# A change to a kernel

A Trainium2 kernel in raw Bass. Each change is traced through the code before it is run; then its result is given, and at the end why.

## The inputs

From the reference program:

~~~python
kernel_name = 'mk_adj_preln_d2_adj_r2_a67b18'
~~~

The reference program's inputs, by name, type and shape:

~~~text
x: float32 [4096, 128]
adj: float32 [4096, 4096]
L0_gnn_embed: float32 [128, 128]
L0_gnn_layer: float32 [256, 128]
L0_gnn_embed_bias: float32 [128]
L0_gnn_layer_bias: float32 [128]
L1_gnn_beta1: float32 [1]
L1_gnn_beta2: float32 [1]
~~~

## The kernel

This version passes the check below. Parts that the changes do not touch are left out, as marked.

~~~python
import numpy as np
import concourse.bass as bass
import concourse.mybir as mybir
from collections import namedtuple
from contextlib import ExitStack
def build(nc, x, adj, adj_t, embed, layer, embed_bias, layer_bias, beta1, beta2, out):
    f32, f16, b16, i32 = mybir.dt.float32, mybir.dt.float16, mybir.dt.bfloat16, mybir.dt.int32
    ACT, ALU, AX = mybir.ActivationFunctionType, mybir.AluOpType, mybir.AxisListType
    ts, ds = bass.ts, bass.ds
    N, F = out.shape
    P = 128
    NB = N // P
    CH = 512
    CB = CH // P
    NC = N // CH
    TB = 4
    NT = NB // TB
# ... lines 18 to 21 left out
    AW = 2 * F + 1
    XP = 4
    EPS, MAX_TANH, LN_EPS, NORM_EPS, LEAK = 1e-7, 1.0 - 1e-6, 1e-5, 1e-12, 0.3
    TINY = 1e-30
    FS = 256.0
# ... lines 27 to 39 left out
    with ctx:
        def sb(name, shape, dt=f32):
            return ctx.enter_context(nc.sbuf_tensor(name, shape, dt))
        def sem(name):
            return ctx.enter_context(nc.semaphore(name))
# ... lines 45 to 47 left out
        x_sb = sb("x_sb", [P, NB, F])
# ... lines 49 to 54 left out
        h1_sb = set1[:, NB * F:2 * NB * F].rearrange("p (b f) -> p b f", f=F)
# ... lines 56 to 59 left out
        src = [src0, set1_h[:, 2 * N:2 * N + NB * AW].rearrange("p (b w) -> p b w", w=AW)]
# ... lines 61 to 77 left out
        t1 = sb("t1", [P, CB, F])
        t2 = sb("t2", [P, CB, F])
        t3 = sb("t3", [P, CB, F])
        rows_x, rows_n = ([t, h_all[:, (1 + MR) * HW + j * CB * F:(1 + MR) * HW + (j + 1) * CB * F]
                           .rearrange("p (b f) -> p b f", f=F)] for j, t in ((0, t1[:, :, :]), (1, t3[:, :, :])))
        at_sb = accs[:, :, :].rearrange("p b w -> p (b w)")[:, 0:CH]
        at_sq = accs[:, :, :].rearrange("p b w -> p (b w)")[:, CH:2 * CH]
# ... lines 85 to 88 left out
        lb = sb("lb", [P, F])
        bsq = sb("bsq", [P, F])
        y2 = sb("y2", [P, 2])
# ... lines 92 to 109 left out
        small = sb("small", [P, 16, NB])
        hh = sb("hh", [P, NB])
# ... lines 112 to 114 left out
        stats = sb("stats", [P, NB, 6])
        mean_var = sb("mean_var", [P, NB, 2])
# ... lines 117 to 119 left out
        acc_ps = ctx.enter_context(nc.psum_tensor("acc_ps", [P, CB, 512], f32))
        g_ps = [s_ps[:, i, 0:CH].rearrange("p (b f) -> p b f", f=F) for i in range(2)]
        h1_ps = [s_ps[:, i // 2, ts(i % 2, CH)].rearrange("p (b f) -> p b f", f=F) for i in range(4)]
        gb_ps = acc_ps[:, 0, 0:NB]
        w_ps = s_ps[:, 0, 0:CH].rearrange("p (b f) -> p b f", f=F)
        xt_ps = s_ps[:, 1, 0:CH]
        ht_ps = [acc_ps[:, 2 + i, :] for i in range(2)]
        n_ps = acc_ps[:, 2, 0:CB]
        w_last_ps = acc_ps[:, 3, :].rearrange("p (b f) -> p b f", f=F)
        xt_before_ps = xt_ps
        columns_ps = s_ps[:, 0, ds((SB - 1) * CH, CH)]
        columns = t2[:, :, :].rearrange("p b f -> p (b f)")
        score_ps = s_ps[:, 0, :]
        turn_ps = s_ps[:, 1, :].rearrange("p (b j) -> p b j", b=CB)
        own_ps = acc_ps[:, 0:2, 0:2 * PW]
        mir_ps = acc_ps[:, 2:4, 0:2 * PW]
        sums_all_ps = acc_ps[:, 0, 2 * PW:3 * PW]
        slot_ps = s_ps[:, 0, 0:CH]
        early_ps = acc_ps[:, 1, 0:AW]
# ... lines 139 to 142 left out
        tile_in = [sem(f"tile_in{k}") for k in range(NT)]
        agg_tiles = sem("agg_tiles")
        vec = sem("vec")
        asked = sem("asked")
        told = sem("told")
# ... lines 148 to 161 left out
        at_ready = sem("at_ready")
        w_done = sem("w_done")
        w_read = sem("w_read")
        xn_ready = [sem(f"xn_ready{i}") for i in range(2)]
        xt_done = [sem(f"xt_done{i}") for i in range(2)]
# ... lines 167 to 172 stand in the diff
        ph_done = [sem(f"ph_done{i}") for i in range(2)]
        pl_done = [sem(f"pl_done{i}") for i in range(2)]
        pl_early = sem("pl_early")
        pv_done = [sem(f"pv_done{i}") for i in range(2)]
        acc_out = [sem(f"acc_out{i}") for i in range(2)]
# ... lines 178 to 218 left out
        class Chain:
            def __init__(self, eng, s):
                self.eng, self.s, self.base, self.n = eng, s, 0, 0
            def __call__(self, ins):
                ins.then_inc(self.s, 1)
                self.n += 1
                self.eng.wait_ge(self.s, self.base + self.n)
        Half = namedtuple("Half", "la a b h n off pair row own_tile mir_tile")
        Row = namedtuple("Row", "la a first last")
# ... lines 228 to 238 left out
                        off = off_count[0] if b > a else None
                        off_count[0] += b > a
                        half.append(Half(la, a, b, h, len(half), off, off // 2 if b > a else None, la * NC + a,
                                         own_tile, own_tile + 1))
        NH = len(half)
# ... lines 244 to 250 stand in the diff
        SUMS_AT_OF = {4: (0, 1), 5: (2,), 6: (3,), 7: (4,), 8: (5,), 14: (6,), SUMS_AT: (7,)}
        def tile_wait(eng, q):
            eng.wait_ge(tile_in[q % AR], 16 * (NC + q // AR + 1))
        def at(n):
# ... lines 255 to 261 stand in the diff
        @block.sync
        def _(sp):
            for i in range(XP):
                sp.dma_start(x_sb[:, ts(i, NB // XP), :], x_v[:, ts(i, NB // XP), :]).then_inc(x_in[i], 16)
            def load(k, c):
                sp.dma_start(ring[:, k, :, :], adj_tiles[k, c, :, :, :]).then_inc(tile_in[k], 16)
            for k in range(NT):
                load(k, 0)
            with sp.Fori(1, NC) as c:
                for k in range(NT):
                    sp.wait_ge(agg_tiles, (c - 1) * NT + (k + 1))
                    load(k, c)
            def pair_tiles():
                for q, (k, c, _, _) in enumerate(tile_of):
                    if q < AR:
                        sp.wait_ge(agg_tiles, (NC - 1) * NT + (q + 1))
# ... lines 278 to 285 left out
            def all_tiles():
                for la in range(2):
                    for k in range(NT):
                        if la == 0:
                            sp.wait_ge(agg_tiles, (NC - 1) * NT + (k + 1))
# ... lines 291 to 293 left out
                    with sp.Fori(1, NC) as c:
                        for k in range(NT):
# ... lines 296 to 303 left out
        def _(pool):
# ... lines 305 to 310 left out
            pool.affine_select(out=ident[:, :], in_=ident[:, :], compare_op=ALU.not_equal, fill=1.0,
                               base=0, pattern=[[-1, P]], channel_multiplier=1).then_inc(consts_made, 1)
            pool.wait_ge(consts_made, 6)
            pool.memset(tiny[ds(QP, QP), :], 0.0).then_inc(consts_made, 1)
            pool.wait_ge(consts_made, 7)
            pool.wait_ge(h1_done, NC)
            pool.memset(src[0][:, :, 2 * F:AW], FS).then_inc(consts_made, 1)
            pool.wait_ge(xn_ready[0], NC)
            pool.wait_ge(agg_tiles, NC * NT)
            pool.memset(src[1][:, :, 2 * F:AW], FS).then_inc(consts_made, 1)
# ... lines 321 to 333 left out
            with pool.Fori(0, NC) as c:
                pool.wait_ge(out_ready, c + 1)
                pool.dma_start(out_v[:, ds(c * CB, CB), :], x_sb[:, ds(c * CB, CB), :]).then_inc(stored, 16)
            pool.wait_ge(stored, 16 * NC)
        @block.tensor
        def _(pe):
# ... lines 340 to 369 left out
            def layer_product(w_ps):
# ... lines 371 to 375 left out
                last.then_inc(w_done, 1)
# ... lines 377 to 380 left out
            def aggregate(c, parity, prev, prev2):
                agg = acc_ps[:, parity, :]
                for k in range(NT):
                    pe.wait_ge(tile_in[k], 16 * c + 16)
                    if prev2 and k == 0:
                        pe.wait_ge(at_ready, c - 1)
# ... lines 387 to 392 left out
                    last.then_inc(agg_tiles, 1)
                    if prev and k == 0:
                        pe.wait_ge(at_ready, c)
                        wait(pe, w_read, c - 1)
                        layer_product(w_ps)
                    if prev2 and k == 3:
                        pe.wait_ge(xn_ready[0], c - 1)
# ... lines 400 to 411 left out
            def last_products():
                pe.wait_ge(at_ready, NC)
                layer_product(w_last_ps)
            def before_last_columns():
                pe.wait_ge(xn_ready[0], NC - 1)
# ... lines 417 to 461 left out
            def chunk(la, c, first):
# ... lines 463 to 474 left out
                elif la == 0:
                    pe.wait_ge(xn_ready[1], c)
# ... lines 477 to 483 left out
            def shifted_attention(la):
                if la == 0:
# ... lines 486 to 488 left out
                    pe.wait_ge(xn_ready[0], NC)
# ... lines 490 to 499 left out
                if la == 0:
# ... lines 501 to 503 left out
                    pe.wait_ge(xn_ready[1], NC)
# ... lines 505 to 531 left out
            def mirrored_sum(x):
                pe.wait_ge(mir_made, x.off + 1)
                wait(pe, flushed, x.pair)
                if x.off == 0:
                    pe.wait_ge(w_read, NC)
# ... lines 537 to 584 left out
            def columns_turned(n):
                la, c = turned_at[n]
                rows = rows_n[c % 2] if la else t3
                pe.wait_ge(xn_ready[la], c + 1)
# ... lines 589 to 613 left out
            pe.wait_ge(w_read, NC - 1)
# ... lines 615 to 623 left out
        def _(act):
# ... lines 625 to 627 left out
            for dst, s in ((w1[:, F:2 * F], layer[0:F, :]), (w2[:, :], layer[F:2 * F, :]),
                           (lb[:, :], layer_bias.rearrange("(a f) -> a f", a=1).to_broadcast([P, F])),
# ... lines 630 to 632 left out
            asks = [0, 0]
            def on(func, dst, s, **kw):
                asks[1] += 1
                act.wait_ge(asked, asks[0] + asks[1])
                nc.scalar.activation(dst, s, func, **kw).then_inc(told, 1)
            def log_terms(z, plus, minus):
                on(ACT.Ln, plus, z, bias=1.0)
                on(ACT.Ln, minus, z, bias=1.0, scale=-1.0)
            def sm(i, w):
                return small[:, i, 0:w]
            def relu(r):
                act.wait_ge(xs_ready, r + 1)
                nc.scalar.activation(h_sb[:, ts(r, CB), :], scr_b[:, ts(r, CB), :], ACT.Relu).then_inc(h_ready, 1)
            def g_out(r):
                act.wait_ge(g_done, r + 1)
                for b in range(CB):
                    q = r * CB + b
                    nc.scalar.activation(h1_sb[:, q, :], g_ps[r % 2][:, b, :], ACT.Square,
                                         accum_out=small[:, 10, q:q + 1])
                nc.scalar.activation(scr_a[:, ts(r, CB), :], g_ps[r % 2], ACT.Copy).then_inc(g_copied, 1)
            def h1_out(r):
# ... lines 654 to 656 left out
                nc.scalar.activation(h1_sb[:, ts(r, CB), :], h1_ps[r % 4], ACT.Copy).then_inc(h1_copied, 1)
            relu(0)
            for r in range(NC):
# ... lines 660 to 662 left out
                nc.scalar.activation(ht_sb[:, ds(r * CH, CH)], ht_ps[r % 2], ACT.Copy).then_inc(ht_copied, 1)
# ... lines 664 to 666 left out
            log_terms(sm(4, NB), sm(5, NB), sm(6, NB))
            on(ACT.Tanh, sm(5, NB), sm(4, NB))
            for r in range(NC // 2):
                h1_out(r)
            log_terms(sm(4, NB), sm(5, NB), sm(6, NB))
            for r in range(NC // 2, NC):
                h1_out(r)
            start = asks[1]
# ... lines 675 to 682 stand in the diff
                else:
# ... lines 684 to 709 stand in the diff
                turn(c2 * 2, 0, False)
                turn(c2 * 2 + 1, 1, False)
            turn(NC - 2, 0, False)
            asks_gnn = start + NC * ASKS_CHUNK
            def exps(la, c, t):
                act.wait_ge(clamped[la], c * NS + (t + 1))
                nc.scalar.activation(e_ring[:, t % ER, :], e_ring[:, t % ER, :], ACT.Exp,
                                     bias=p_log[:, 0:1]).then_inc(exp_done[la], 1)
            def p_hi(la, c, t):
                act.wait_ge(mask_done[la], c * NS + (t + 1))
                wait(act, pv_done[la], c * NS + (t + 1 - LAG))
                nc.scalar.activation(ph_ring[:, t % LAG, :], m_ring[:, t % LAG, :], ACT.Copy)\
                    .then_inc(ph_done[la], 1)
            def sums_leave(la, c):
                act.wait_ge(pv_done[la], c * NS + NS)
                nc.scalar.activation(sums_in, acc_ps[:, :, 0:PW], ACT.Copy).then_inc(acc_out[la], 1)
            def ask_of(la, c, n):
                act.wait_ge(asked, c * ASKS_ROWS[la] + (asks_la[la] + n + 1))
            def averages(la, c):
                ask_of(la, c, 0)
                for b in range(CB):
                    last = nc.scalar.activation(t1[:, b, :], sums_in[:, b, 0:F], ACT.Copy, scale=small[:, 0, b:b + 1])
                last.then_inc(told, 1)
            def squares(c):
                ask_of(0, c, 1)
                for b in range(CB):
                    last = nc.scalar.activation(t2[:, b, :], t1[:, b, :], ACT.Square,
                                                accum_out=small[:, 2, b:b + 1])
                last.then_inc(told, 1)
            def rows_hi(c):
                nc.scalar.activation(src[1][:, ds(c * CB, CB), F:2 * F], t1[:, :, :], ACT.Copy, scale=FS)\
                    .then_inc(told, 1)
            def normalised(c):
                ask_of(0, c, 2)
                for b in range(CB):
                    last = nc.scalar.activation(t3[:, b, :], t1[:, b, :], ACT.Copy, scale=small[:, 1, b:b + 1])
                last.then_inc(xn_ready[1], 1)
            def column_sums_leave(la, part, ps):
                act.wait_ge(sums_done[la], part + 1)
                nc.scalar.activation(col_sums[:, part, :], ps, ACT.Copy).then_inc(sums_out[la], 1)
            def chunk(la, c, first):
                for t in range(NS):
                    if la == 0 and not first and t == NS - 1:
                        split_columns(1, c - 1, slot_ps)
                    exps(la, c, t)
                    if la == 0 and not first and t == NS - 3:
                        normalised(c - 1)
                    if not first and t == LAG - 2:
# ... lines 758 to 760 left out
                    elif not first:
                        p_hi(la, c - 1, NS - 1)
                    if not first and t == LAG:
                        averages(la, c - 1)
                    if la == 0 and not first and t == LAG + 4:
# ... lines 766 to 770 left out
            def shifted_attention(la):
# ... lines 772 to 781 left out
                if la == 0:
                    squares(NC - 1)
# ... lines 784 to 786 left out
                    split_columns(1, NC - 1, slot_ps)
            def raise_scores(x):
                act.wait_ge(scored, x.n + 1)
                wait(act, own_added, x.n + 1 - VR)
                nc.scalar.activation(values[x.n % VR], score_ps, ACT.Exp, bias=beta_bias[:, x.la:x.la + 1],
                                     scale=beta_scale[:, x.la:x.la + 1]).then_inc(raised, 1)
            def high_halves(x):
# ... lines 794 to 798 left out
                nc.scalar.activation(halves(words[x.n % WR])[:, WORD_HI, :], values[x.n % VR], ACT.Copy)\
                    .then_inc(hi_made, 1)
            def first_flush(x):
# ... lines 802 to 804 left out
                nc.scalar.activation(mirror_sums[:, ds(x.b * CB, CB), :].rearrange("p (k b) w -> p k (b w)", k=2),
                                     mir_ps, ACT.Copy).then_inc(flushed, 1)
            def first_total(i):
                act.wait_ge(row_summed, i + 1)
                wait(act, inverse_made, i)
                nc.scalar.activation(sums_in.rearrange("p (k b) w -> p k (b w)", k=2), own_ps, ACT.Copy)\
                    .then_inc(total_made, 1)
            def row_averages(i):
                act.wait_ge(inverse_made, i + 1)
                for b in range(CB):
                    last = nc.scalar.activation(rows_x[i % 2][:, b, :], sums_in[:, b, 0:F], ACT.Copy,
                                                scale=fin[:, i % 2, 0, b:b + 1])
                last.then_inc(averaged, 1)
            def row_squares(i):
                act.wait_ge(leaked, i + 1)
                wait(act, xt_done[1], i - 1)
                for b in range(CB):
                    last = nc.scalar.activation(rows_n[i % 2][:, b, :], rows_x[i % 2][:, b, :], ACT.Square,
                                                accum_out=fin[:, i % 2, 1, b:b + 1])
                last.then_inc(squared, 1)
                nc.scalar.activation(src[1][:, ds(i * CB, CB), F:2 * F], rows_x[i % 2], ACT.Copy, scale=FS)\
                    .then_inc(src_hi, 1)
            def row_normalised(i):
                act.wait_ge(scale_made, i + 1)
                for b in range(CB):
                    last = nc.scalar.activation(rows_n[i % 2][:, b, :], rows_x[i % 2][:, b, :], ACT.Copy,
                                                scale=fin[:, i % 2, 2, b:b + 1])
                last.then_inc(xn_ready[1], 1)
            def columns_leave(n):
                la, c = turned_at[n]
                act.wait_ge(xt_done[la], c + 1)
                if la:
                    wait(act, xt_lo[1], c)
                nc.scalar.activation(columns, columns_ps, ACT.Copy).then_inc(columns_out, 1)
            def columns_high(n):
                la, c = turned_at[n]
                act.wait_ge(columns_out, columns_before[n] + 1)
                nc.scalar.activation(xt[la][:, 0, ds(c * CH, CH)], columns, ACT.Copy).then_inc(xt_hi[la], 1)
            def slot(n):
                if n % LAYER == SUMS_AT + 1:
                    la = n // LAYER
# ... lines 846 to 848 left out
                    nc.scalar.activation(sums_all, sums_all_ps, ACT.Copy).then_inc(sums_copied, 1)
                    act.wait_ge(sums_copied, la + 1)
                    nc.scalar.activation(sums_parts, sums_all, ACT.Copy).then_inc(sums_split, 1)
# ... lines 852 to 867 left out
                if i is not None and i < NC:
                    row_squares(i)
                i = row_ending.get(n - 9)
                if i is not None and i < NC:
                    row_normalised(i)
# ... lines 873 to 879 stand in the diff
            act.wait_ge(flags, 1)
            with act.If(act.value_load(beta_big[0:1, 0:1]) == 0):
                pairs()
            with act.Else():
                for la in range(2):
                    shifted_attention(la)
        @block.vector
        def _(dve):
            step = Chain(dve, vec)
            answers, asks = [0, 0], [0]
            V = nc.vector
            def ask(ins, n=1):
                ins.then_inc(asked, n)
                asks[0] += n
                dve.wait_ge(asked, answers[0] + asks[0])
            def answered(n=1):
                answers[1] += n
                dve.wait_ge(told, answers[0] + answers[1])
            def sm(i, w):
                return small[:, i, 0:w]
            def total(dst, s):
                step(V.tensor_reduce(dst, s, axis=AX.X, op=ALU.add))
            def inv_sqrt(y, v, t):
                step(V.tensor_scalar(y.bitcast(i32), v.bitcast(i32), 1, None, ALU.logical_shift_right))
                step(V.tensor_scalar(y.bitcast(i32), y.bitcast(i32), -1.0, float(0x5F3759DF), ALU.mult, ALU.add))
                for _ in range(3):
                    step(V.tensor_tensor(t, y, y, ALU.mult))
                    step(V.scalar_tensor_tensor(t, t, -0.5, v, ALU.mult, ALU.mult))
                    step(V.scalar_tensor_tensor(y, t, 1.5, y, ALU.add, ALU.mult))
            def norm(n, rn, squares, eps, w):
                v, t = sm(14, w), sm(15, w)
                step(V.tensor_scalar(v, squares, TINY, None, ALU.max))
                inv_sqrt(rn, v, t)
# ... lines 913 to 919 stand in the diff
                step(V.tensor_scalar(s, u, 1.0 / 13, None, ALU.mult))
# ... lines 921 to 926 stand in the diff
                step(V.tensor_scalar(u, z, SERIES, None, ALU.is_lt))
# ... lines 928 to 939 stand in the diff
                step(V.tensor_tensor(x2, al, al, ALU.mult))
                V.tensor_scalar(xy, xy, 2.0, 1.0, ALU.mult, ALU.add)
                step(V.tensor_tensor(x2, x2, ww, ALU.mult))
                step(V.scalar_tensor_tensor(den, x2, y, xy, ALU.mult, ALU.add))
                step(V.tensor_scalar(den, den, EPS, None, ALU.max))
                V.scalar_tensor_tensor(xy, xy, y, al, ALU.add, ALU.mult)
                step(V.reciprocal(den, den))
                V.tensor_scalar(x2, x2, -1.0, 1.0, ALU.mult, ALU.add)
                step(V.tensor_tensor(xy, xy, den, ALU.mult))
                step(V.tensor_tensor(x2, x2, den, ALU.mult))
            def blocks(r):
                return range(r * CB, (r + 1) * CB)
            for i in range(XP):
                dve.wait_ge(x_in[i], 16)
                for b in range(i * NB // XP, (i + 1) * NB // XP):
                    ins = V.bn_stats(stats[:, b, :], x_sb[:, b, :])
                step(ins)
                V.memset(sm(0, NB), 0.0)
                for b in range(i * NB // XP, (i + 1) * NB // XP):
                    ins = V.bn_aggr(mean_var[:, b, :], stats[:, b, :])
            step(ins)
            step(V.tensor_scalar(sm(0, NB), mean_var[:, :, 1], LN_EPS, None, ALU.add))
            inv_sqrt(sm(1, NB), sm(0, NB), sm(2, NB))
            for r in range(NC):
                for b in blocks(r):
                    ins = V.tensor_scalar(scr_b[:, b, :], x_sb[:, b, :], mean_var[:, b, 0:1], small[:, 1, b:b + 1],
                                          ALU.subtract, ALU.mult)
# ... lines 967 to 969 left out
            V.scalar_tensor_tensor(bsq[:, :], w1[:, 0:F], 1.0, eb[:, :], ALU.mult, ALU.mult,
                                   accum_out=web[:, :]).then_inc(web_made, 1)
            dve.wait_ge(weights_in, 16 * 5)
            for i, b in enumerate((eb, lb)):
                dve.wait_ge(web_made, i + 1)
                V.scalar_tensor_tensor(bsq[:, :], b[:, :], 1.0, b[:, :], ALU.mult, ALU.mult,
                                       accum_out=y2[:, i:i + 1]).then_inc(web_made, 1)
            for b in range(NB):
                ins = V.scalar_tensor_tensor(v_sb[:, b, :], scr_b[:, b, :], 0.0, scr_b[:, b, :],
                                             ALU.max, ALU.mult, accum_out=hh[:, b:b + 1])
            step(ins)
            norm(sm(0, NB), sm(1, NB), hh[:, :], EPS, NB)
            atanh_over(sm(2, NB), sm(0, NB), sm(1, NB), NB)
            dve.wait_ge(g_copied, NC)
            norm(sm(0, NB), sm(1, NB), sm(10, NB), EPS, NB)
            dve.wait_ge(gb_done, 1)
            product_scalars(sm(0, NB), sm(2, NB), gb_ps, sm(10, NB), y2[:, 0:1], NB)
# ... lines 987 to 989 left out
            step(V.tensor_scalar(sm(7, NB), x2, y2[:, 0:1], None, ALU.mult))
            V.tensor_tensor(rr, rr, sm(10, NB), ALU.mult)
            step(V.scalar_tensor_tensor(cross, cross, 2.0, sm(7, NB), ALU.mult, ALU.add))
            step(V.tensor_tensor(cross, cross, x2, ALU.mult))
            step(V.tensor_tensor(rr, rr, cross, ALU.add))
            norm(sm(0, NB), sm(1, NB), rr, EPS, NB)
            atanh_over(sm(2, NB), sm(0, NB), sm(1, NB), NB)
            V.tensor_tensor(xy, xy, sm(2, NB), ALU.mult)
            step(V.tensor_tensor(x2, x2, sm(2, NB), ALU.mult))
            V.tensor_scalar(scr_b[:, 0, :], eb[:, :], small[:, 13, 0:1], None, ALU.mult).then_inc(bias_part, 1)
            for b in range(NB):
                if b + 1 < NB:
                    V.tensor_scalar(scr_b[:, b + 1, :], eb[:, :], small[:, 13, b + 1:b + 2], None, ALU.mult)\
                        .then_inc(bias_part, 1)
                dve.wait_ge(bias_part, b + 1)
                V.scalar_tensor_tensor(v_sb[:, b, :], scr_a[:, b, :], small[:, 12, b:b + 1],
                                       scr_b[:, b, :], ALU.mult, ALU.add).then_inc(v_ready, 1)
            step(V.tensor_scalar(beta_nsign[:, :], beta[:, :], -1.0, None, ALU.mult))
            step(V.tensor_tensor(beta_abs[:, :], beta[:, :], beta_nsign[:, :], ALU.max))
            step(V.tensor_scalar(beta_scale[:, :], beta[:, :], 1.0 / FS ** 2, None, ALU.mult))
            step(V.tensor_scalar(beta_bias[:, :], beta_abs[:, :], -1.0, P_LOG, ALU.mult, ALU.add))
            step(V.tensor_scalar(beta_sign[:, :], beta[:, :], 0.0, None, ALU.is_ge))
            step(V.tensor_scalar(beta_sign[:, :], beta_sign[:, :], 2.0, -1.0, ALU.mult, ALU.add))
            step(V.tensor_scalar(beta_nsign[:, :], beta_sign[:, :], -1.0, None, ALU.mult))
            step(V.tensor_tensor(beta_top[:, :], beta_abs[:, 0:1], beta_abs[:, 1:2], ALU.max))
            V.tensor_scalar(beta_big[:, :], beta_top[:, :], BETA_MAX, None, ALU.is_gt).then_inc(flags, 1)
            assert asks[0] == answers[1]
            start = answers[1]
            steps_start = step.n
            def split_columns(la, c, ps):
# ... lines 1020 to 1027 stand in the diff
                dve.wait_ge(w_done, c + 1)
                norm(sm(4, CB), sm(1, CB), n_ps, EPS, CB)
# ... lines 1030 to 1043 stand in the diff
                                                 accum_out=small[:, 2, CB + b:CB + b + 1])
                step(ins)
                V.tensor_tensor(sm(7, CB), sm(7, CB), n_ps, ALU.mult)
                for b in range(CB):
                    ins = V.scalar_tensor_tensor(t2[:, b, :], t1[:, b, :], 1.0, lb[:, :], ALU.mult, ALU.mult,
                                                 accum_out=small[:, 9, b:b + 1])
                step(ins)
# ... lines 1051 to 1065 stand in the diff
                for b in range(CB):
# ... lines 1067 to 1078 stand in the diff
                step(ins)
                V.tensor_scalar(small[:, 2, 0:CB], mean_var[:, 0:CB, 1], LN_EPS, None, ALU.add)
# ... lines 1081 to 1101 stand in the diff
                step(V.tensor_tensor(sm(0, CB), sm(0, CB), sm(1, CB), ALU.mult))
                step(V.tensor_scalar(sm(0, CB), sm(0, CB), NORM_EPS, None, ALU.max))
                step(V.reciprocal(sm(1, CB), sm(0, CB)))
                for b in range(CB):
# ... lines 1106 to 1121 stand in the diff
                wait(dve, mask_done[la], c * NS + (t + 1 - ER))
                V.tensor_scalar(e_ring[:, t % ER, :], s_ps[:, t % 2, :], beta_scale[:, la:la + 1], 0.0,
                                ALU.mult, ALU.min).then_inc(clamped[la], 1)
            def mask(la, c, t):
                k, half_tile = t * SB // TB, t * SB % TB
                dve.wait_ge(exp_done[la], c * NS + (t + 1))
# ... lines 1128 to 1133 left out
            def p_lo(la, c, t, n=1):
                dve.wait_ge(ph_done[la], c * NS + (t + 1))
                wait(dve, pv_done[la], c * NS + (t + 1 - LAG))
                V.tensor_tensor(pl_ring[:, t % LAG, :], m_ring[:, t % LAG, :], ph_ring[:, t % LAG, :],
                                ALU.subtract).then_inc(pl_done[la], n)
            def averages(la, c):
                step.base, step.n = c * ROWS[la] + steps_la[la], 0
# ... lines 1141 to 1143 left out
                step(V.tensor_scalar(sm(1, CB), den, TINY, None, ALU.max))
                V.reciprocal(sm(0, CB), sm(1, CB)).then_inc(asked, 1)
            def mean_rows(la, c, part):
                if part == 0:
                    dve.wait_ge(told, c * TOLD_ROWS[la] + (told_la[la] + 1))
                for b in range(part * CB // 2, (part + 1) * CB // 2):
                    ins = V.scalar_tensor_tensor(t1[:, b, :], mean_row[:, :], zero[:, b:b + 1], t1[:, b, :],
                                                 ALU.mult, ALU.add)
# ... lines 1152 to 1154 left out
            def leaky(la, c):
                dve.wait_ge(vec, c * ROWS[la] + (steps_la[la] + step.n))
                ins = V.scalar_tensor_tensor(t1[:, :, :], t1[:, :, :], LEAK, t1[:, :, :], ALU.mult, ALU.max)
                if la == 0:
                    ins.then_inc(asked, 1)
                else:
                    step(ins)
                    rows = ds(c * CB, CB)
                    V.tensor_tensor(x_sb[:, rows, :], x_sb[:, rows, :], t1[:, :, :], ALU.add).then_inc(out_ready, 1)
            def rows_lo(c):
                rows = ds(c * CB, CB)
                dve.wait_ge(told, c * TOLD_ROWS[0] + (told_la[0] + 3))
                V.scalar_tensor_tensor(src[1][:, rows, 0:F], t1[:, :, :], FS, src[1][:, rows, F:2 * F],
                                       ALU.mult, ALU.subtract)
            NORM_PARTS = 13
            def norm_part(la_c, i):
                v, y, w = sm(2, CB), sm(1, CB), sm(3, CB)
                if i == 0:
                    dve.wait_ge(told, la_c * TOLD_ROWS[0] + (told_la[0] + 2))
# ... lines 1174 to 1182 left out
                elif i == NORM_PARTS - 1:
                    V.tensor_scalar(y, y, 1.0 / NORM_EPS, FS, ALU.min, ALU.mult).then_inc(asked, 1)
                    return
                elif i % 3 == 0:
                    ins = V.tensor_tensor(w, y, y, ALU.mult)
                elif i % 3 == 1:
                    ins = V.scalar_tensor_tensor(w, w, -0.5, v, ALU.mult, ALU.mult)
                else:
                    ins = V.scalar_tensor_tensor(y, w, 1.5, y, ALU.add, ALU.mult)
# ... lines 1192 to 1197 left out
            def chunk(la, c, first):
                for t in range(NS):
                    between = la == 0 and not first
# ... lines 1201 to 1240 left out
            def row_maxima(la):
                dve.wait_ge(xt_lo[la], NC)
                with dve.Fori(0, NB) as b:
                    dve.wait_ge(rows_in[la], b * 16 + 16)
                    for j in range(NC):
# ... lines 1246 to 1249 left out
                        V.scalar_tensor_tensor(t2[:, :, :].rearrange("p b f -> p (b f)"), s_ps[:, 0, 0:CH],
                                               beta_sign[:, la:la + 1], t1[:, :, :].rearrange("p b f -> p (b f)"),
                                               ALU.mult, ALU.add).then_inc(max_step[la], 1)
# ... lines 1253 to 1256 left out
                    V.tensor_reduce(ext[:, ds(b, 1)], ext8[:, :], axis=AX.X, op=ALU.max).then_inc(rows_used[la], 1)
# ... lines 1258 to 1302 left out
            def flush(x):
# ... lines 1304 to 1306 left out
                V.tensor_tensor(kept, kept, mir_ps, ALU.add).then_inc(flushed, 1)
            def row_total(i):
                r = rows_of[i]
                both = sums_in.rearrange("p (k b) w -> p k (b w)", k=2)
                if r.a:
                    dve.wait_ge(row_summed, i + 1)
                    dve.wait_ge(flushed, half[r.first].la * NP + r.a * NC - r.a * (r.a + 1) // 2)
                    V.tensor_tensor(both, own_ps, mirror_sums[:, ds(r.a * CB, CB), :]
                                    .rearrange("p (k b) w -> p k (b w)", k=2), ALU.add).then_inc(total_made, 1)
                dve.wait_ge(total_made, i + 1)
                V.reciprocal(fin[:, i % 2, 0, :], sums_in[:, :, F]).then_inc(inverse_made, 1)
            def row_leaky(i):
# ... lines 1319 to 1321 left out
                if r.la == 1:
                    dve.wait_ge(leaked, i + 1)
                    q = ds(r.a * CB, CB)
                    V.tensor_tensor(x_sb[:, q, :], x_sb[:, q, :], t, ALU.add).then_inc(out_ready, 1)
            def row_scale(i, part):
# ... lines 1327 to 1342 left out
                else:
                    newton()
                    newton()
                    V.tensor_scalar(y, y, 1.0 / NORM_EPS, FS, ALU.min, ALU.mult).then_inc(scale_made, 1)
            row_steps = [0]
            def low_rows(i):
                q = ds(i * CB, CB)
                dve.wait_ge(src_hi, i + 1)
                V.scalar_tensor_tensor(src[1][:, q, 0:F], rows_x[i % 2], FS, src[1][:, q, F:2 * F],
                                       ALU.mult, ALU.subtract)
            def columns_low(n):
                la, c = turned_at[n]
                dve.wait_ge(xt_hi[la], c + 1)
                V.tensor_tensor(xt[la][:, 1, ds(c * CH, CH)], columns, xt[la][:, 0, ds(c * CH, CH)], ALU.subtract)\
                    .then_inc(xt_lo[la], 1)
            def sums_in_parts(la):
                dve.wait_ge(sums_split, 4 * la + 1)
                tail, last = ds(2 * QP, 2 * QP), ds(3 * QP, QP)
                V.tensor_tensor(sums_left[tail], sums_all[tail], sums_parts[tail, :], ALU.subtract)\
# ... lines 1362 to 1365 left out
                V.tensor_tensor(sums_parts[last, :], sums_left[last], sums_parts[last, :], ALU.subtract)\
# ... lines 1367 to 1391 left out
                    row_scale(i, 0)
                i = row_ending.get(n - 8)
                if i is not None and i < NC:
                    row_scale(i, 1)
                    low_rows(i)
# ... lines 1397 to 1403 stand in the diff
            with dve.If(dve.value_load(beta_big[0:1, 0:1]) == 0):
                pairs()
            with dve.Else():
                for la in range(2):
                    shifted_attention(la)
# ... lines 1409 to 1423 left out
~~~

## The check

Each version is built for the chip and then run in the instruction-level simulator with its race detector on. The run must end, and the outputs must be finite and agree with the reference within bounds. A version can fail by a data race, a semaphore race, a deadlock, NaN or inf, wrong values, a read of memory that it has not written, or a refusal by the build. The simulator fills memory that was never written with NaN and refuses most reads of bytes that still belong to an earlier tile.

## Change 1, to the kernel above

~~~diff
--- before.py
+++ after.py
@@ -167,6 +167,7 @@
         xt_hi = [sem(f"xt_hi{i}") for i in range(2)]
         xt_lo = [sem(f"xt_lo{i}") for i in range(2)]
         columns_out = sem("columns_out")
+        chunk_rows = sem("chunk_rows")
         s_done = [sem(f"s_done{i}") for i in range(2)]
         exp_done = [sem(f"exp_done{i}") for i in range(2)]
         mask_done = [sem(f"mask_done{i}") for i in range(2)]
@@ -244,7 +245,7 @@
         LAYER = NH // 2
         NP = NC * (NC - 1) // 2
         row_ending = {r.last: i for i, r in enumerate(rows_of)}
-        LAST_CHUNK_AT = 12
+        LAST_CHUNK_AT = 11
         turned_at = {LAST_CHUNK_AT: (0, NC - 1), **{rows_of[a].last + 10: (1, a) for a in range(NC)}}
         columns_before = {n: sum(m < n for m in turned_at) for n in turned_at}
         SUMS_AT = 2 * NC - 1
@@ -255,7 +256,7 @@
             return half[n] if 0 <= n < NH else None
         def c_last(c):
             return isinstance(c, int) and c == NC - 1
-        PAUSES = 12
+        PAUSES = 11
         ASKS_CHUNK = 5
         ASKS_ROWS = (3, 1)
         block = ctx.enter_context(nc.Block())
@@ -675,8 +676,7 @@
             def split_columns(la, c, ps):
                 act.wait_ge(xt_done[la], c + 1)
                 nc.scalar.activation(xt[la][:, 0, ds(c * CH, CH)], ps, ACT.Copy).then_inc(xt_hi[la], 1)
-            def gnn_chunk(c, parity, first, pause=None):
-                pause = pause or (lambda i: None)
+            def gnn_chunk(c, parity, first):
                 act.wait_ge(agg_tiles, c * NT + NT)
                 if first:
                     act.wait_ge(h1_copied, NC)
@@ -684,26 +684,67 @@
                     act.wait_ge(w_done, c)
                 nc.scalar.activation(at_sq, acc_ps[:, parity, :], ACT.Square)
                 nc.scalar.activation(at_sb, acc_ps[:, parity, :], ACT.Copy).then_inc(at_ready, 1)
-                pause(-1)
                 on(ACT.Tanh, sm(5, CB), sm(4, CB))
                 if c_last(c):
                     split_columns(0, c - 1, xt_before_ps)
-                for i in range(4):
-                    pause(i)
                 log_terms(sm(4, CB), sm(5, CB), sm(6, CB))
-                pause(4)
                 if not first and not c_last(c):
                     split_columns(0, c - 1, xt_ps)
                 on(ACT.Tanh, sm(5, CB), sm(4, CB))
-                for i in (5, 6):
+                on(ACT.Copy, x_sb[:, ds(c * CB, CB), :], t1[:, :, :])
+            def turn(c, parity, first):
+                asks[0], asks[1] = c * ASKS_CHUNK + start, 0
+                gnn_chunk(c, parity, first)
+                assert asks[1] == ASKS_CHUNK
+            def last_chunk(pause):
+                c = NC - 1
+                asks[0], asks[1] = c * ASKS_CHUNK + start, 0
+                rows = ds(c * CB, CB)
+                def asked_for():
+                    asks[1] += 1
+                    act.wait_ge(asked, asks[0] + asks[1])
+                act.wait_ge(agg_tiles, c * NT + NT)
+                act.wait_ge(w_done, c)
+                nc.scalar.activation(at_sq, acc_ps[:, 1, :], ACT.Square)
+                nc.scalar.activation(at_sb, acc_ps[:, 1, :], ACT.Copy).then_inc(at_ready, 1)
+                pause(-1)
+                on(ACT.Tanh, sm(5, CB), sm(4, CB))
+                split_columns(0, c - 1, xt_before_ps)
+                pause(0)
+                pause(1)
+                asked_for()
+                for b in range(CB):
+                    last = nc.scalar.activation(t3[:, b, :], t1[:, b, :], ACT.Square,
+                                                accum_out=small[:, 2, CB + b:CB + b + 1])
+                last.then_inc(told, 1)
+                for i in (2, 3, 4):
                     pause(i)
-                on(ACT.Copy, x_sb[:, ds(c * CB, CB), :], t1[:, :, :])
-                for i in range(7, PAUSES):
+                log_terms(sm(4, CB), sm(5, CB), sm(6, CB))
+                pause(5)
+                on(ACT.Tanh, sm(5, CB), sm(4, CB))
+                for i in (6, 7, 8):
                     pause(i)
-            def turn(c, parity, first, pause=None):
-                asks[0], asks[1] = c * ASKS_CHUNK + start, 0
-                gnn_chunk(c, parity, first, pause)
-                assert asks[1] == ASKS_CHUNK
+                on(ACT.Copy, x_sb[:, rows, :], t1[:, :, :])
+                asked_for()
+                for b in range(CB):
+                    nc.scalar.activation(t2[:, b, :], t1[:, b, :], ACT.Relu,
+                                         bias=small[:, 3, b:b + 1]).then_inc(chunk_rows, 1)
+                for b in range(CB):
+                    act.wait_ge(chunk_rows, b + 1)
+                    last = nc.scalar.activation(t3[:, b, :], t2[:, b, :], ACT.Square,
+                                                accum_out=small[:, 2, CB + b:CB + b + 1])
+                last.then_inc(told, 1)
+                pause(9)
+                asked_for()
+                for b in range(CB):
+                    last = nc.scalar.activation(t2[:, b, :], t2[:, b, :], ACT.Copy, scale=small[:, 1, b:b + 1])
+                last.then_inc(chunk_rows, 1)
+                act.wait_ge(chunk_rows, CB + 1)
+                nc.scalar.activation(src[0][:, rows, F:2 * F], t2[:, :, :], ACT.Copy, scale=FS).then_inc(told, 1)
+                for b in range(CB):
+                    last = nc.scalar.activation(t3[:, b, :], t2[:, b, :], ACT.Copy, scale=small[:, 9, b:b + 1])
+                last.then_inc(xn_ready[0], 1)
+                pause(10)
             turn(0, 0, True)
             turn(1, 1, False)
             with act.Fori(1, NC // 2 - 1) as c2:
@@ -873,7 +914,7 @@
             def between(i):
                 slot(i + 1)
             def pairs():
-                turn(NC - 1, 1, False, between)
+                last_chunk(between)
                 for n in range(PAUSES + 1, NH + 4):
                     slot(n)
             asks_la = [asks_gnn, asks_gnn + NC * ASKS_ROWS[0]]
@@ -913,7 +954,7 @@
                 V.tensor_tensor(n, rn, v, ALU.mult)
                 step(V.tensor_scalar(rn, rn, 1.0 / eps, None, ALU.min))
                 step(V.tensor_scalar(n, n, eps, None, ALU.max))
-            def atanh_over(c, n, rn, w):
+            def atanh_over(c, n, rn, w, meanwhile=None):
                 z, lp, lm, u, s = (sm(i, w) for i in (4, 5, 6, 7, 8))
                 ask(V.tensor_scalar(z, n, MAX_TANH, None, ALU.min), 2)
                 step(V.tensor_tensor(u, z, z, ALU.mult))
@@ -921,6 +962,8 @@
                 for k in (11, 9, 7, 5, 3):
                     step(V.scalar_tensor_tensor(s, s, 1.0 / k, u, ALU.add, ALU.mult))
                 step(V.scalar_tensor_tensor(s, s, 1.0, z, ALU.add, ALU.mult))
+                if meanwhile:
+                    meanwhile()
                 answered(2)
                 step(V.tensor_tensor(lp, lp, lm, ALU.subtract))
                 step(V.scalar_tensor_tensor(s, lp, -0.5, s, ALU.mult, ALU.add))
@@ -928,12 +971,14 @@
                 step(V.tensor_tensor(s, s, u, ALU.mult))
                 step(V.scalar_tensor_tensor(s, lp, 0.5, s, ALU.mult, ALU.add))
                 step(V.tensor_tensor(c, s, rn, ALU.mult))
-            def product_scalars(nw, c, gb, ww, y, w):
+            def product_scalars(nw, c, gb, ww, y, w, meanwhile=None):
                 z, th, den, al, xy, x2 = (sm(i, w) for i in (4, 5, 6, 11, 12, 13))
                 step(V.tensor_tensor(z, nw, c, ALU.mult))
                 ask(V.tensor_scalar(z, z, EPS, None, ALU.max))
                 step(V.reciprocal(al, z))
                 step(V.tensor_tensor(al, al, c, ALU.mult))
+                if meanwhile:
+                    meanwhile()
                 answered()
                 step(V.tensor_tensor(al, al, th, ALU.mult))
                 V.tensor_tensor(xy, al, gb, ALU.mult)
@@ -1020,8 +1065,7 @@
                 dve.wait_ge(xt_hi[la], c + 1)
                 V.tensor_tensor(xt[la][:, 1, ds(c * CH, CH)], ps, xt[la][:, 0, ds(c * CH, CH)], ALU.subtract)\
                     .then_inc(xt_lo[la], 1)
-            def gnn_chunk(c, first, pause=None):
-                pause = pause or (lambda i: None)
+            def gnn_chunk(c, first):
                 w_in = w_last_ps if c_last(c) else w_ps
                 rows = ds(c * CB, CB)
                 both, squares = slice(CB, 2 * CB), small[:, 2, 0:2 * CB]
@@ -1030,14 +1074,12 @@
                 ask(V.tensor_copy(sm(4, CB), sm(4, CB)))
                 if c_last(c):
                     split_columns(0, c - 1, xt_before_ps)
-                pause(0)
                 answered()
                 step(V.tensor_tensor(sm(3, CB), sm(5, CB), sm(1, CB), ALU.mult))
                 for b in range(CB):
                     ins = V.scalar_tensor_tensor(t1[:, b, :], w_in[:, b, :], small[:, 3, b:b + 1],
                                                  h1_sb[:, c * CB + b, :], ALU.mult, ALU.add)
                 step(ins)
-                pause(1)
                 V.tensor_tensor(sm(7, CB), sm(3, CB), sm(3, CB), ALU.mult)
                 for b in range(CB):
                     ins = V.scalar_tensor_tensor(t2[:, b, :], t1[:, b, :], 1.0, t1[:, b, :], ALU.mult, ALU.mult,
@@ -1051,15 +1093,11 @@
                 V.tensor_copy(sm(10, CB), small[:, 2, both]).then_inc(w_read, 1)
                 dve.wait_ge(w_read, c + 1)
                 step(V.tensor_tensor(small[:, 2, 0:CB], sm(7, CB), hh[:, rows], ALU.add))
-                pause(2)
                 norm(sm(0, 2 * CB), sm(1, 2 * CB), squares, EPS, 2 * CB)
-                pause(3)
                 atanh_over(sm(2, CB), sm(0, CB), sm(1, CB), CB)
-                pause(4)
                 if not first and not c_last(c):
                     split_columns(0, c - 1, xt_ps)
                 product_scalars(small[:, 0, both], sm(2, CB), sm(9, CB), sm(10, CB), y2[:, 1:2], CB)
-                pause(5)
                 for b in range(CB):
                     ins = V.tensor_scalar(t2[:, b, :], lb[:, :], small[:, 13, b:b + 1], None, ALU.mult)
                 step(ins)
@@ -1067,12 +1105,10 @@
                     ins = V.scalar_tensor_tensor(t1[:, b, :], t1[:, b, :], small[:, 12, b:b + 1], t2[:, b, :],
                                                  ALU.mult, ALU.add)
                 step(ins)
-                pause(6)
                 ask(V.tensor_tensor(t1[:, :, :], x_sb[:, rows, :], t1[:, :, :], ALU.add))
                 for b in range(CB):
                     ins = V.bn_stats(stats[:, b, :], t1[:, b, :])
                 step(ins)
-                pause(7)
                 V.memset(sm(0, CB), 0.0)
                 for b in range(CB):
                     ins = V.bn_aggr(mean_var[:, b, :], stats[:, b, :])
@@ -1081,21 +1117,17 @@
                 for b in range(CB):
                     ins = V.tensor_scalar(t2[:, b, :], t1[:, b, :], mean_var[:, b, 0:1], None, ALU.subtract)
                 step(ins)
-                pause(8)
                 for b in range(CB):
                     ins = V.scalar_tensor_tensor(t3[:, b, :], t2[:, b, :], 0.0, t2[:, b, :], ALU.max, ALU.mult,
                                                  accum_out=small[:, 2, CB + b:CB + b + 1])
                 step(ins)
-                pause(9)
                 step(V.tensor_scalar(squares, squares, TINY, None, ALU.max))
                 inv_sqrt(sm(1, 2 * CB), squares, sm(3, 2 * CB))
-                pause(10)
                 for b in range(CB):
                     ins = V.tensor_scalar(t2[:, b, :], t2[:, b, :], 0.0, small[:, 1, b:b + 1], ALU.max, ALU.mult)
                 step(ins)
                 V.tensor_tensor(sm(0, CB), small[:, 1, both], small[:, 2, both], ALU.mult)
                 step(V.tensor_scalar(src[0][:, rows, F:2 * F], t2[:, :, :], FS, None, ALU.mult))
-                pause(11)
                 answered()
                 step(V.scalar_tensor_tensor(src[0][:, rows, 0:F], t2[:, :, :], FS, src[0][:, rows, F:2 * F],
                                             ALU.mult, ALU.subtract))
@@ -1106,16 +1138,83 @@
                     ins = V.tensor_scalar(t3[:, b, :], t2[:, b, :], small[:, 1, b:b + 1], FS, ALU.mult, ALU.mult)
                 ins.then_inc(xn_ready[0], 1)
             STEPS = 82
-            def gnn_turn(c, first, pause=None):
+            def gnn_turn(c, first):
                 step.base, step.n = c * STEPS + steps_start, 0
                 answers[0], answers[1], asks[0] = c * ASKS_CHUNK + start, 0, 0
-                gnn_chunk(c, first, pause)
+                gnn_chunk(c, first)
                 assert step.n == STEPS and answers[1] == ASKS_CHUNK, (step.n, answers[1])
             gnn_turn(0, True)
             with dve.Fori(1, NC - 1) as c:
                 gnn_turn(c, False)
             steps_gnn = steps_start + NC * STEPS
             asks_gnn = start + NC * ASKS_CHUNK
+            def last_chunk(pause):
+                c = NC - 1
+                step.base, step.n = c * STEPS + steps_start, 0
+                answers[0], answers[1], asks[0] = c * ASKS_CHUNK + start, 0, 0
+                rows = ds(c * CB, CB)
+                both, squares = slice(CB, 2 * CB), small[:, 2, 0:2 * CB]
+                dve.wait_ge(w_done, c + 1)
+                norm(sm(4, CB), sm(1, CB), n_ps, EPS, CB)
+                ask(V.tensor_copy(sm(4, CB), sm(4, CB)))
+                split_columns(0, c - 1, xt_before_ps)
+                pause(0)
+                answered()
+                step(V.tensor_tensor(sm(3, CB), sm(5, CB), sm(1, CB), ALU.mult))
+                for b in range(CB):
+                    ins = V.scalar_tensor_tensor(t1[:, b, :], w_last_ps[:, b, :], small[:, 3, b:b + 1],
+                                                 h1_sb[:, c * CB + b, :], ALU.mult, ALU.add)
+                ask(ins)
+                V.tensor_tensor(sm(7, CB), sm(3, CB), sm(3, CB), ALU.mult)
+                pause(1)
+                for b in range(CB):
+                    ins = V.scalar_tensor_tensor(t2[:, b, :], t1[:, b, :], 1.0, lb[:, :], ALU.mult, ALU.mult,
+                                                 accum_out=small[:, 9, b:b + 1])
+                step(ins)
+                V.tensor_tensor(sm(7, CB), sm(7, CB), n_ps, ALU.mult).then_inc(w_read, 1)
+                dve.wait_ge(w_read, c + 1)
+                V.tensor_tensor(small[:, 2, 0:CB], sm(7, CB), hh[:, rows], ALU.add)
+                pause(2)
+                answered()
+                step(V.tensor_copy(sm(10, CB), small[:, 2, both]))
+                norm(sm(0, 2 * CB), sm(1, 2 * CB), squares, EPS, 2 * CB)
+                pause(3)
+                atanh_over(sm(2, CB), sm(0, CB), sm(1, CB), CB, lambda: pause(4))
+                product_scalars(small[:, 0, both], sm(2, CB), sm(9, CB), sm(10, CB), y2[:, 1:2], CB,
+                                lambda: pause(5))
+                pause(6)
+                for b in range(CB):
+                    ins = V.tensor_scalar(t2[:, b, :], lb[:, :], small[:, 13, b:b + 1], None, ALU.mult)
+                step(ins)
+                for b in range(CB):
+                    ins = V.scalar_tensor_tensor(t1[:, b, :], t1[:, b, :], small[:, 12, b:b + 1], t2[:, b, :],
+                                                 ALU.mult, ALU.add)
+                step(ins)
+                pause(7)
+                ask(V.tensor_tensor(t1[:, :, :], x_sb[:, rows, :], t1[:, :, :], ALU.add))
+                for b in range(CB):
+                    ins = V.bn_stats(stats[:, b, :], t1[:, b, :])
+                step(ins)
+                V.memset(sm(0, CB), 0.0)
+                for b in range(CB):
+                    ins = V.bn_aggr(mean_var[:, b, :], stats[:, b, :])
+                step(ins)
+                V.tensor_scalar(small[:, 2, 0:CB], mean_var[:, 0:CB, 1], LN_EPS, None, ALU.add)
+                ask(V.tensor_scalar(sm(3, CB), mean_var[:, 0:CB, 0], -1.0, None, ALU.mult))
+                pause(8)
+                answered(2)
+                step(V.tensor_scalar(squares, squares, TINY, None, ALU.max))
+                inv_sqrt(sm(1, 2 * CB), squares, sm(3, 2 * CB))
+                step(V.tensor_tensor(sm(0, CB), small[:, 1, both], small[:, 2, both], ALU.mult))
+                step(V.tensor_tensor(sm(0, CB), sm(0, CB), sm(1, CB), ALU.mult))
+                step(V.tensor_scalar(sm(0, CB), sm(0, CB), NORM_EPS, None, ALU.max))
+                step(V.reciprocal(sm(9, CB), sm(0, CB)))
+                ask(V.tensor_scalar(sm(9, CB), sm(9, CB), FS, None, ALU.mult))
+                pause(9)
+                answered()
+                V.scalar_tensor_tensor(src[0][:, rows, 0:F], t2[:, :, :], FS, src[0][:, rows, F:2 * F],
+                                       ALU.mult, ALU.subtract)
+                pause(10)
             tile_base = [16 * NC * (1 + la) for la in range(2)]
             def clamp(la, c, t):
                 dve.wait_ge(s_done[la], c * NS + (t + 1))
@@ -1397,7 +1496,7 @@
             def between(i):
                 slot(i + 1)
             def pairs():
-                gnn_turn(NC - 1, False, between)
+                last_chunk(between)
                 for n in range(PAUSES + 1, NH + 5):
                     slot(n)
             dve.wait_ge(flags, 1)
~~~

### Trace

1. The hunks in order.
 - New semaphore `chunk_rows`.
 - `LAST_CHUNK_AT` and `PAUSES` go from 12 to 11. This moves the turn of chunk NC-1 (`t3` to `columns_ps` to `t2`) one slot earlier.
 - ScalarE: `gnn_chunk` and `turn` lose `pause`. A new `last_chunk` squares, applies Relu, scales, writes `src[0]` high rows and `t3`, and increments `xn_ready[0]`.
 - ScalarE `pairs` calls `last_chunk`.
 - VectorE: `atanh_over` and `product_scalars` gain `meanwhile`. `gnn_chunk` and `gnn_turn` lose `pause`.
 - A new VectorE `last_chunk` is added and called from `pairs`.

2. Semaphore names and constants. `chunk_rows` is touched on ScalarE only: CB = 4 Relu increments, with waits for 1, 2, 3, 4, then one more and a wait for 5 (`CB + 1`). No other engine increments it. The kernel-wide semaphore total cannot be formed from the printed lines, and one more is small growth.

3. Do `asked` and `told` agree?
 - VectorE asks: tensor_copy 1; t1 rows 2; atanh `ask(..., 2)` gives 4; product 5; x plus t1 6; negated mean 7; scaled `sm(9)` 8.
 - ScalarE waits: Tanh 1, `asked_for` 2, two Ln 3 and 4, Tanh 5, Copy 6, `asked_for` 7 and 8.
 - `told`: Tanh 1, squares 2, Ln 3 and 4, Tanh 5, Copy 6, squares 7, high rows 8.
 - `answered`: 1, 2, 4, 5, then `answered(2)` 7, then 8. The counts match.
 - `ASKS_CHUNK = 5` still describes `gnn_chunk`. The 8 occur only in the `pairs` branch, while `asks_la` serves the other branch. The old bases therefore hold.

4. Can the pauses deadlock? Both engines call `slot(i + 1)` for pause i.
 - ScalarE runs slots 0, 1 and 2 before `told` 2. VectorE reaches slot 2 by `pause(1)` and slot 3 by `pause(2)`, both before `answered` 2. So ScalarE slot 2 can be fed, and ScalarE then reaches slot 3 after the squares.
 - ScalarE runs slots 3 to 5 before the Ln pair. VectorE places slot 4 before its ask, and slot 5 as `meanwhile`, before `answered(2)`.
 - Slot 6 sits before the ScalarE Tanh and before the VectorE `answered()`.
 - ScalarE slots 7 to 9 stand before Copy. VectorE slots 7 and 8 need no answer, and slot 9 stands before `answered(2)`.
 - Slot 10 lies before `answered` 8 and before `asked_for` 8, whose ask is already posted.
 No cycle appears. After the last pause (10, slot 11) the loops start at `PAUSES + 1` = 12, so no slot is skipped.

5. Early VectorE half. `ask(ins)` waits for the last t1 row. ScalarE reads `t1` into `t3`. The previous reader of `t3` is PE's turn of chunk NC-2, which `split_columns(0, c - 1, ...)` closes on ScalarE by its wait on `xt_done[0]` >= c. VectorE only reads `t1` until `told` 2 is met. The squares land in `small[:, 2, CB:2CB]`, and VectorE writes the disjoint `0:CB`. The copy to `sm(10)` stands after `answered()`, and `norm` follows a `step`.

6. PSUM release. `w_read` is incremented by the product with `n_ps`. The reads of `w_last_ps` completed under `ask(ins)`, and `norm` read `n_ps` earlier. PE's `pe.wait_ge(w_read, NC)` for banks 2 and 3 stays sound. ScalarE's new squares read SBUF `t1`, not PSUM. `w_read` reaches c + 1 = NC.

7. Same-engine hazards. `sm(7)` is squared without a wait, but `step(ins)` on a later instruction stands before its reuse. The Trainium skill warns that VectorE read-after-write needs a wait, and every such pair here has one between. `V.tensor_scalar(small[:, 2, 0:CB]...)` is covered by the following ask. On ScalarE, Relu rows are waited for through `chunk_rows` before Square reads them, and the scaled `t2` through the wait for 5.

8. Relu arithmetic. `t2 = relu(t1 - mean)` with bias `small[:, 3, b]` = -mean, asked at 7. `sm(3, 2 * CB)` becomes scratch only after `told` 7. The factor `small[:, 1, b]` is the reciprocal root of variance. It survives because the reciprocal now goes to `sm(9)`. `t3 = t2 * small[:, 9, b]` includes FS, as the removed row did with FS separately. The high and low rows have the same formula. `sm(9)` was last read by `product_scalars`, before ask 6. The values agree.

9. The removed VectorE `xn_ready[0]` increment. It used to follow the low-row write under `step`. Now ScalarE increments it, and VectorE's `V.scalar_tensor_tensor(src[0][:, rows, 0:F], t2...)` carries no increment. Who orders it before PE reads `src[0]` of chunk NC-1? Pairs with that chunk follow slot 11, and their VectorE-made data is issued after the low rows on a queue the Trainium skill calls strict FIFO. The exact PE waits are left out.

10. Does `columns_leave` overwrite `t2` while VectorE still reads it? Its waits are `xt_done[0]` >= NC, reached through `xn_ready[0]`, and for la 0 nothing on VectorE. The printed chain alone does not order it after the low-row read. Slot work before it includes `raise_scores`, which waits on `own_added`, and `high_halves`; the waits inside the latter and the slot order are left out. PE's part of the turn is also partly left out. A VectorE event from slot 11 there would close it. This place stays open.

11. Pool and overlay. Pool waits for `xn_ready[0]` = NC before `src[1]` is set over `h1_sb`. The last `h1_sb` read precedes ask 2, and ScalarE passed that ask before incrementing, so the order holds. Operands: the ScalarE bias and scale are [P, 1] fp32 and all tensors are in SBUF, so they are legal.

12. Weighing. Counts, slots, values and PSUM release close. The riskiest access is the low-row read of `t2` against `columns_leave`; only the left-out slot waits can order it, while the low-row write is followed by later VectorE signals. If a fault exists it would be a data race there. The printed lines establish no certain fault, so the forecast leans to a pass.

Verdict before the run: it passes the check (chance of passing: 63 in 100).

### Result

The version failed with a data race.

~~~text
RaceCondition: Single-core race (core 0)
WRITE(t2) without proper synchronization with prior op READ(t2) which is DVE instruction #1390, but this WRITE is only synchronized with DVE instructions through #1389.
Prior Instruction I-16228 : DVE TensorScalarPtr wait:S[told]>=48 out=[dt.float16@src0_set+7196:[[8224, 128], [257, 4], [1, 128]]] in=[dt.float32@t2_set:[[512, 128], [1, 512]], 256, dt.float16@src0_set+7324:[[8224, 128], [257, 4], [1, 128]]] op0=AluOpType.mult reverse0=False op1=AluOpType.subtract reverse1=False apply_transpose=False is_tensor_scalar_addr=False is_scalar_tensor_tensor=True is_tensor_tensor_scan=False negate_second_output=False 
Current Instruction I-13064 : ACT Activation wait:S[xt_done0]>=8 out=[dt.float32@t2_set:[[512, 128], [1, 512]]] in=[dt.float32@s_ps_set+512:[[2048, 128], [1, 512]], 0, 1, 0] func=ActivationFunctionType.Copy  update:S[columns_out]++1
~~~

## Trying a fix

Step 10 names this fault. The message's prior read of `t2`, DVE #1390 after `told` >= 48, is the low-row instruction. Its missing increment leaves `columns_leave`, after `xt_done0` >= 8, covered only through #1389. A ninth ask before `xn_ready[0]` restores the lost order.

~~~diff
--- before.py
+++ after.py
@@ -742,4 +742,5 @@
                 act.wait_ge(chunk_rows, CB + 1)
                 nc.scalar.activation(src[0][:, rows, F:2 * F], t2[:, :, :], ACT.Copy, scale=FS).then_inc(told, 1)
+                asked_for()
                 for b in range(CB):
                     last = nc.scalar.activation(t3[:, b, :], t2[:, b, :], ACT.Copy, scale=small[:, 9, b:b + 1])
@@ -1213,6 +1214,6 @@
                 pause(9)
                 answered()
-                V.scalar_tensor_tensor(src[0][:, rows, 0:F], t2[:, :, :], FS, src[0][:, rows, F:2 * F],
-                                       ALU.mult, ALU.subtract)
+                ask(V.scalar_tensor_tensor(src[0][:, rows, 0:F], t2[:, :, :], FS, src[0][:, rows, F:2 * F],
+                                           ALU.mult, ALU.subtract))
                 pause(10)
             tile_base = [16 * NC * (1 + la) for la in range(2)]
~~~

The low-row completion now precedes `xn_ready[0]`, hence the turn and `columns_leave`. ScalarE posts `told` 8 before waiting for ask 9, and both engines have slot 10 behind them, so no cycle shows. The other branch keeps its bases. PE's exact order around slots 10 and 11 is left out, and another race may have been hidden, notably in the left-out slot work; a pass is still likely. Chance of passing: 82 in 100.

The patched version passed the check.

The pass confirms that ordering the low-row read before `xn_ready[0]` closes the race and that the added wait does not deadlock; it was not run on a chip. It adds more order than needed: ScalarE's last `t3` rows and PE's turn no longer overlap the low-row instruction, and `ask` makes VectorE wait too. A wait for the ninth ask in `columns_leave`, for la 0 only, looks sufficient for this race.

## Why change 1 failed

The engines run independently unless a semaphore joins them. The message shows that no wait, printed or left out, joined the low-row read of `t2` to the copy in `columns_leave`. Before the change, VectorE finished the low rows under `step` and only then made `t3` and incremented `xn_ready[0]`, so the waits leading to the copy also covered the read. A chip could overwrite `t2` first and spoil the low halves in `src[0]`; how often was not measured, and the head start through PE likely makes it rare.

The trace in hindsight. Step 10 asked the right question and found that for la 0 `columns_leave` waits on "nothing on VectorE", then left it open. Step 12 turned that into "the forecast leans to a pass", with an unprinted slot wait as the only thing that could order the read. The printed lines already showed that the old cover was gone: `xn_ready[0]` had moved to ScalarE, and the low-row instruction, immediately before `pause(10)`, had no increment. That pause is slot 11, the value of `LAST_CHUNK_AT`. The patched version puts the cover back at the moved increment.

Step 9 noticed the moved increment but asked only about PE reading `src[0]`, and rested on strict FIFO issue. The Trainium skill's VectorE page says the DRAIN between operations is not a data-visibility fence, so issue order alone proves no completion. Step 7 also misread one line: `sm(3)` is squared into `sm(7)`.

To carry over. When a semaphore increment moves from one engine to another, list every access of the old engine that the increment used to cover, reads of a reused buffer included, and check that another wait still orders each one before the next access that conflicts with it: the next writer after a read, the next reader or writer after a write, and in PSUM another engine's next access of any kind to the same bank and quadrant. Add a wait where none does.
